# Attention phase: gather ring of eight slots, a four-slot reload ring, and a deeper software pipeline across the tensor, scalar and vector engines

A Trainium2 kernel in raw Bass, reviewed for correctness before it was run.

## The reference

~~~python
import numpy as np
import jax
import jax.numpy as jnp
def _softmax(x, axis=-1):
    return jax.nn.softmax(x, axis=axis)
def _gelu(x):
    return jax.nn.gelu(x, approximate=True)
def _silu(x):
    return jax.nn.silu(x)
def _sigmoid(x):
    return jax.nn.sigmoid(x)
def _layernorm(x, axis=-1, eps=1e-05):
    m = jnp.mean(x, axis=axis, keepdims=True)
    v = jnp.var(x, axis=axis, keepdims=True)
    return (x - m) / jnp.sqrt(v + eps)
def _scatter_add(tgt, idx, src, axis=0):
    return tgt.at[idx].add(src)
def _segment_sum(src, seg, n):
    return jax.ops.segment_sum(src, seg, n)
kernel_name = 'mk_gnn_preln_d2_gnn_r8_45853c'
def setup_inputs(seed: int=0):
    np.random.seed(seed)
    _w = jnp.asarray
    def _rec_inputs():
        import jax
        import jax.numpy as jnp
        _gk = jax.random.key(seed)
        x = -0.0005121 + 1.001 * jax.random.normal(jax.random.fold_in(_gk, 1), (6250, 64), jnp.float32)
        src = jax.random.randint(jax.random.fold_in(_gk, 2), (200000,), 0, 6250, jnp.int32)
        dst = jnp.minimum((6250 * jax.random.uniform(jax.random.fold_in(_gk, 3), (200000,)) ** 2.0).astype(jnp.int32), 49999)
        _o = jnp.argsort(dst, stable=True)
        src = src[_o]
        dst = dst[_o]
        edge_attr_64 = -8.16379e-05 + 0.999858 * jax.random.normal(jax.random.fold_in(_gk, 12), (200000, 64), jnp.float32)
        return (x, src, dst, edge_attr_64)
    x, src, dst, edge_attr_64 = _rec_inputs()
    def _L0_gnn_setup():
        import jax, jax.numpy as jnp
        import numpy as np
        N = 6250
        E = 100000
        DIN = 64
        DEMB = 64
        H = 4
        DH = DEMB // H
        DFFN = DIN
        SLOPE = 0.2
        key = jax.random.key(seed)
        ks = jax.random.split(key, 9)
        s = 0.05
        return {'node_attr': jax.random.normal(ks[0], (N, DIN), jnp.float32), 'edge_index': jax.random.randint(ks[1], (E, 2), 0, N, dtype=jnp.int32), 'Wl': jax.random.normal(ks[2], (DEMB, DIN), jnp.float32) * s, 'Wr': jax.random.normal(ks[3], (DEMB, DIN), jnp.float32) * s, 'att': jax.random.normal(ks[4], (1, H, DH), jnp.float32) * s, 'W1': jax.random.normal(ks[5], (DFFN, DEMB + DIN), jnp.float32) * s, 'b1': jnp.zeros((DFFN,), jnp.float32), 'W2': jax.random.normal(ks[6], (DEMB, DFFN), jnp.float32) * s, 'b2': jnp.zeros((DEMB,), jnp.float32)}
    _L0_gnn_all = _L0_gnn_setup()
    _L0_gnn_in = {k: v for k, v in _L0_gnn_all.items() if k in ('Wl', 'Wr', 'att', 'W1', 'b1', 'W2', 'b2')}
    del _L0_gnn_all
    def _L1_gnn_setup():
        import jax, jax.numpy as jnp
        import numpy as np
        N_NODES = 12500
        N_EDGES = 200000
        EMB = 64
        BN_EPS = 1e-05
        key = jax.random.key(seed)
        ks = jax.random.split(key, 8)
        node_feats = jax.random.normal(ks[0], (N_NODES, EMB), dtype=jnp.float32)
        edge_feats = jax.random.normal(ks[1], (N_EDGES, EMB), dtype=jnp.float32)
        src = jax.random.randint(ks[2], (N_EDGES,), 0, N_NODES, dtype=jnp.int32)
        dst = jax.random.randint(ks[3], (N_EDGES,), 0, N_NODES, dtype=jnp.int32)
        lim1 = 1.0 / np.sqrt(EMB)
        lim2 = 1.0 / np.sqrt(2 * EMB)
        W1 = jax.random.uniform(ks[4], (EMB, 2 * EMB), minval=-lim1, maxval=lim1, dtype=jnp.float32)
        b1 = jax.random.uniform(ks[5], (2 * EMB,), minval=-lim1, maxval=lim1, dtype=jnp.float32)
        W2 = jax.random.uniform(ks[6], (2 * EMB, EMB), minval=-lim2, maxval=lim2, dtype=jnp.float32)
        b2 = jax.random.uniform(ks[7], (EMB,), minval=-lim2, maxval=lim2, dtype=jnp.float32)
        bn_gamma = jnp.ones((EMB,), dtype=jnp.float32)
        bn_beta = jnp.zeros((EMB,), dtype=jnp.float32)
        return {'node_feats': node_feats, 'edge_feats': edge_feats, 'src': src, 'dst': dst, 'W1': W1, 'b1': b1, 'W2': W2, 'b2': b2, 'bn_gamma': bn_gamma, 'bn_beta': bn_beta}
    _L1_gnn_all = _L1_gnn_setup()
    _L1_gnn_in = {k: v for k, v in _L1_gnn_all.items() if k in ('W1', 'b1', 'W2', 'b2', 'bn_gamma', 'bn_beta')}
    del _L1_gnn_all
    return {'x': x, 'src': src, 'dst': dst, 'edge_attr_64': edge_attr_64, 'L0_gnn_Wl': _L0_gnn_in['Wl'], 'L0_gnn_Wr': _L0_gnn_in['Wr'], 'L0_gnn_att': _L0_gnn_in['att'], 'L0_gnn_W1': _L0_gnn_in['W1'], 'L0_gnn_b1': _L0_gnn_in['b1'], 'L0_gnn_W2': _L0_gnn_in['W2'], 'L0_gnn_b2': _L0_gnn_in['b2'], 'L1_gnn_W1': _L1_gnn_in['W1'], 'L1_gnn_b1': _L1_gnn_in['b1'], 'L1_gnn_W2': _L1_gnn_in['W2'], 'L1_gnn_b2': _L1_gnn_in['b2'], 'L1_gnn_bn_gamma': _L1_gnn_in['bn_gamma'], 'L1_gnn_bn_beta': _L1_gnn_in['bn_beta']}
def reference(x, src, dst, edge_attr_64, L0_gnn_Wl, L0_gnn_Wr, L0_gnn_att, L0_gnn_W1, L0_gnn_b1, L0_gnn_W2, L0_gnn_b2, L1_gnn_W1, L1_gnn_b1, L1_gnn_W2, L1_gnn_b2, L1_gnn_bn_gamma, L1_gnn_bn_beta):
    import jax
    import jax.numpy as jnp
    def _L0_gnn_ref(node_attr, edge_index, Wl, Wr, att, W1, b1, W2, b2):
        import jax, jax.numpy as jnp
        import numpy as np
        N = 6250
        E = 100000
        DIN = 64
        DEMB = 64
        H = 4
        DH = DEMB // H
        DFFN = DIN
        SLOPE = 0.2
        ngl = (node_attr @ Wl.T).reshape(N, H, DH)
        ngr = (node_attr @ Wr.T).reshape(N, H, DH)
        idx = jnp.concatenate([edge_index, edge_index[:, ::-1]], axis=0)
        src, dst = (idx[:, 0], idx[:, 1])
        gl = ngl[src]
        gr = ngr[dst]
        score = (att * jax.nn.leaky_relu(gl + gr, SLOPE)).sum(-1)
        m = jax.ops.segment_max(score, src, num_segments=N)
        ex = jnp.exp(score - m[src])
        denom = jax.ops.segment_sum(ex, src, num_segments=N)
        alpha = ex / (denom[src] + 1e-16)
        out = jax.ops.segment_sum(gr * alpha[:, :, None], src, num_segments=N)
        out = out.reshape(N, H * DH)
        h = jnp.concatenate([out, node_attr], axis=1)
        h = jax.nn.gelu(h @ W1.T + b1, approximate=False)
        return h @ W2.T + b2
    def _L1_gnn_ref(node_feats, edge_feats, src, dst, W1, b1, W2, b2, bn_gamma, bn_beta):
        import jax, jax.numpy as jnp
        import numpy as np
        N_NODES = 12500
        N_EDGES = 200000
        EMB = 64
        BN_EPS = 1e-05
        n_nodes = node_feats.shape[0]
        msg = node_feats[src] + edge_feats
        agg = jax.ops.segment_sum(msg, dst, num_segments=n_nodes)
        h = jax.nn.relu(agg @ W1 + b1) @ W2 + b2
        mean = jnp.mean(h, axis=0)
        var = jnp.mean(jnp.square(h - mean), axis=0)
        h = (h - mean) * jax.lax.rsqrt(var + BN_EPS) * bn_gamma + bn_beta
        return h
    edge_index_t = jnp.stack([src, dst], axis=1)
    h = jnp.maximum(_layernorm(x, axis=-1), 0.0)
    x = x + _L0_gnn_ref(h, edge_index_t, L0_gnn_Wl, L0_gnn_Wr, L0_gnn_att, L0_gnn_W1, L0_gnn_b1, L0_gnn_W2, L0_gnn_b2)
    h = jnp.maximum(_layernorm(x, axis=-1), 0.0)
    x = x + _L1_gnn_ref(h, edge_attr_64, src, dst, L1_gnn_W1, L1_gnn_b1, L1_gnn_W2, L1_gnn_b2, L1_gnn_bn_gamma, L1_gnn_bn_beta)
    return x
_drawn_inputs = setup_inputs
def setup_inputs(seed=0):
    import zlib
    import numpy as np
    out = dict(_drawn_inputs(seed))
    spreads = {'L0_gnn_b1': (0.0, 0.1),
     'L0_gnn_b2': (0.0, 0.1),
     'L1_gnn_bn_gamma': (1.0, 0.2),
     'L1_gnn_bn_beta': (0.0, 0.1)}
    factors = {'L0_gnn_Wl': 64.0,
     'L0_gnn_Wr': 2.783,
     'L0_gnn_att': 34.984,
     'L1_gnn_b1': 8.0,
     'L1_gnn_b2': 64.0}
    for name, (base, spread) in spreads.items():
        noise = np.random.default_rng([zlib.crc32(name.encode()), seed]).standard_normal(out[name].shape)
        drawn = base * np.exp(spread * noise) if base else spread * noise
        out[name] = jnp.asarray(drawn.astype(out[name].dtype))
    for name, factor in factors.items():
        out[name] = (out[name] * factor).astype(out[name].dtype)
    return out
~~~

## The kernel before

This version passed the check below.

Parts that the change does not touch are left out, as marked.

~~~python
from contextlib import ExitStack
import numpy as np
import concourse.bass as bass
from concourse import mybir
F32 = mybir.dt.float32
BF16 = mybir.dt.bfloat16
I32 = mybir.dt.int32
ALU = mybir.AluOpType
ACT = mybir.ActivationFunctionType
AX = mybir.AxisListType
P = 128
N, E, D = 6250, 200000, 64
HEADS = 4
DH = D // HEADS
SLOPE = 0.2
LN_EPS = 1e-5
BN_EPS = 1e-5
BLOCKS = -(-N // P)
LAST = N - (BLOCKS - 1) * P
EDGE_TILES = 8
EDGE_GROUP = EDGE_TILES * P
EDGE_GROUPS = -(-E // EDGE_GROUP)
FULL_EDGES = (EDGE_GROUPS - 1) * EDGE_GROUP
TAIL_PARTS = (E - FULL_EDGES) // EDGE_TILES
EDGE_COLS = EDGE_GROUPS * EDGE_TILES
FULL_COLS = EDGE_COLS - EDGE_TILES
GROUP_TILES = 4
GROUP = GROUP_TILES * P
LOG_P, LOG_ROW = 7, 12
ROW = 1 << LOG_ROW
SORT_LOG = LOG_P + LOG_ROW
NODE_BITS = 13
NODE_MASK = (1 << NODE_BITS) - 1
KEY_BIT = 1 << (2 * NODE_BITS + 1)
NO_KEY = float(np.array([KEY_BIT | ((1 << 2 * NODE_BITS) - 1)], np.int32).view(np.float32)[0])
CHUNKS = 4
CHUNK_ROWS = 32
GROUPS = 832
assert GROUPS * GROUP >= 2 * E + BLOCKS * (GROUP - 1) and GROUPS * GROUP <= 1 << SORT_LOG
TILES = GROUPS * GROUP_TILES
CHUNK_GROUPS = GROUPS // CHUNKS
CHUNK_TILES = TILES // CHUNKS
ROW_TILES = CHUNK_TILES // CHUNK_ROWS
SCAN = ROW_TILES * P
PAD = 4 * GROUP_TILES
FAR = 8192.0
BIG = 1e30
ACCW = DH + 1
SHIFT = 16384
def at_least(eng, sem, value):
    if isinstance(value, int) and value <= 0:
        return
    eng.wait_ge(sem, value)
def load_blocks(eng, tile, dram, sem):
    full = (BLOCKS - 1) * P
    eng.dma_start(tile[:, 0:BLOCKS - 1, :], dram[0:full, :].rearrange("(b p) f -> p b f", p=P)).then_inc(sem, 16)
    eng.dma_start(tile[0:LAST, BLOCKS - 1, :], dram[full:N, :]).then_inc(sem, 16)
def store_blocks(eng, dram, tile, sem):
    full = (BLOCKS - 1) * P
    eng.dma_start(dram[0:full, :].rearrange("(b p) f -> p b f", p=P), tile[:, 0:BLOCKS - 1, :]).then_inc(sem, 16)
    eng.dma_start(dram[full:N, :], tile[0:LAST, BLOCKS - 1, :]).then_inc(sem, 16)
class Chain:
    def __init__(self, eng, sem):
        self.eng, self.sem, self.n = eng, sem, 0
    def link(self, ins):
        self.n += 1
        ins.then_inc(self.sem, 1)
        self.eng.wait_ge(self.sem, self.n)
class Memory:
    pass
def layernorm_steps(m, chain, dve, x, h, square, s_var, s_std, turn):
    chain.link(nc_reduce(dve, m.mean[:, :], x[:, :, :]))
    chain.link(dve.tensor_scalar(m.mean[:, :], m.mean[:, :], 1.0 / D, None, ALU.mult))
# ... lines 74 to 77 left out
    dve.tensor_scalar(m.var[:, :], m.var[:, :], 1.0 / D, LN_EPS, ALU.mult, ALU.add).then_inc(s_var, 1)
    dve.wait_ge(s_std, turn)
    chain.link(dve.reciprocal(m.rstd[:, :], m.rstd[:, :]))
    chain.link(dve.tensor_tensor(m.mean[:, :], m.rstd[:, :], m.rstd[:, :], ALU.mult))
# ... lines 82 to 88 left out
def build(nc, t, out, stop=None):
    with ExitStack() as whole:
        m = Memory()
        m.nc, m.t, m.out = nc, t, out
        def sb(name, shape, dt, ctx=whole):
            return ctx.enter_context(nc.sbuf_tensor(name, shape, dt))
        def sem(name):
            return whole.enter_context(nc.semaphore(name))
        m.sb, m.sem = sb, sem
        m.bank = [whole.enter_context(nc.psum_tensor(f"bank{i}", [P, 512], F32)) for i in range(8)]
        m.gr_table = nc.dram_tensor("gr_table", (N, D), F32).ap()
        m.h2_table = nc.dram_tensor("h2_table", (N, D), F32).ap()
        m.gr_rows = nc.dram_tensor("gr_rows", (GROUPS, P, GROUP_TILES * D), F32).ap()
# ... lines 102 to 113 left out
        m.w2t = sb("w2t", [D, D], F32)
        m.b2_l0 = sb("b2_l0", [P, D], F32)
        m.w1_l1 = sb("w1_l1", [D, 2 * D], F32)
        m.b1_l1 = sb("b1_l1", [2 * D, 1], F32)
        m.w2_l1 = sb("w2_l1", [2 * D, D], F32)
        m.cols_l1 = sb("cols_l1", [D, 3], F32)
        m.mean = sb("mean", [P, BLOCKS], F32)
        m.var = sb("var", [P, BLOCKS], F32)
        m.rstd = sb("rstd", [P, BLOCKS], F32)
        m.blk_i = sb("blk_i", [1, GROUPS], I32)
        m.blk_f = sb("blk_f", [1, GROUPS], F32)
        m.acc = sb("acc", [P, BLOCKS, HEADS * ACCW], F32)
        layer0, keys_ctx = (whole.enter_context(ExitStack()) for _ in range(2))
        m.gl_parts = sb("gl_parts", [P, BLOCKS, 3 * D], BF16, layer0)
        m.place = sb("place", [P, TILES + PAD], F32, layer0)
        m.row_of = sb("row_of", [P, TILES + PAD], I32, layer0)
        m.pen = sb("pen", [P, TILES], BF16, layer0)
        m.keys = [sb("keys0", [P, ROW], F32, keys_ctx), sb("keys1", [P, ROW], F32, keys_ctx)]
        with ExitStack() as ctx:
            prepare(m, ctx)
        if stop == "prepare":
            return m
        with ExitStack() as ctx:
            final = sort(m, ctx)
        if stop == "sort":
# ... lines 139 to 160 left out
def prepare(m, ctx):
# ... lines 162 to 202 left out
    with nc.Block() as block:
# ... lines 204 to 215 left out
        @block.scalar
        def _(act):
            for dram, tile in (
                (t["L0_gnn_Wl"], w_l0[:, 0, :]), (t["L0_gnn_Wr"], w_l0[:, 1, :]),
# ... lines 220 to 228 left out
            ):
                act.dma_start(tile, dram).then_inc(s_weights, 16)
            act.wait_ge(s_var0, 1)
            nc.scalar.activation(m.rstd[:, :], m.var[:, :], ACT.Sqrt).then_inc(s_std0, 1)
            for r, (b, n) in enumerate(rounds):
                act.wait_ge(s_ht_ps, r + 1)
                if r >= 2:
                    act.wait_ge(s_lr_ps, r - 1)
                nc.scalar.copy(ht[r % 2][:, 0:n * P], bank[r % 2][0:D, 0:n * P]).then_inc(s_ht, 1)
                act.wait_ge(s_lr_ps, r + 1)
                terms = bank[2 + r % 2][:, 0:n * P].rearrange("p (b w f) -> p b w f", w=2, f=D)
                nc.scalar.copy(gl[:, b:b + n, :], terms[:, :, 0, :])
                nc.scalar.copy(gr[:, b:b + n, :], terms[:, :, 1, :]).then_inc(s_lr, 1)
        @block.gpsimd
        def _(pool):
# ... lines 244 to 292 left out
        def _(dve):
# ... lines 294 to 346 left out
            c.link(dve.tensor_single_scalar(unused[:, :, :], unused[:, :, :], (1 << 2 * NODE_BITS) - 1, ALU.bitwise_and))
            pads = m.keys[0][:, 2 * EDGE_COLS:2 * EDGE_COLS + BLOCKS * GROUP_TILES].bitcast(I32)
            c.link(dve.tensor_tensor(pads.rearrange("p (b i) -> p b i", i=GROUP_TILES), unused[:, :, :],
                                     pad_key[:, :].unsqueeze(2).to_broadcast([P, BLOCKS, GROUP_TILES]), ALU.bitwise_or))
            dve.wait_ge(s_end_ps, 1)
            c.link(dve.tensor_copy(end_col[:, :], bank[6][0:BLOCKS, 0:1]))
            dve.tensor_scalar(past[:, :], iota_group[:, :], end_col[:, 0:1], None, ALU.is_ge).then_inc(s_past, 1)
            dve.wait_ge(s_past_ps, 1)
            half = GROUPS // 2
            for i in range(2):
                c.link(dve.tensor_scalar(m.blk_f[:, i * half:(i + 1) * half], bank[6 + i][0:1, 0:half],
                                         float(BLOCKS - 1), None, ALU.min))
            c.link(dve.tensor_copy(m.blk_i[:, :], m.blk_f[:, :]))
def sort(m, ctx):
    nc, sb, sem, bank = m.nc, m.sb, m.sem, m.bank
    bits = sb("bits", [P, LOG_P], I32, ctx)
    sign = sb("sign", [P, LOG_P + 1], F32, ctx)
    turn = sb("turn", [P, LOG_P + 1], F32, ctx)
    s_num = sem("s_num")
    s_chain = sem("s_sort_dve")
    s_ready = sem("s_sort_ready")
    s_tr = sem("s_sort_tr")
# ... lines 369 to 373 left out
    with nc.Block() as block:
# ... lines 375 to 440 left out
        @block.scalar
        def _(act):
            for n in range(turns):
                for k in range(0, banks, 2):
                    act.wait_ge(s_tr, n * banks + k + 1)
                    nc.scalar.copy(m.keys[1 - held[n]][:, 512 * k:512 * (k + 1)], bank[k][:, :]).then_inc(s_act, 1)
    return m.sorted_in
def decode(m, ctx, final):
# ... lines 449 to 465 left out
    with nc.Block() as block:
# ... lines 467 to 483 left out
        @block.scalar
        def _(act):
            for n in range(2):
                for k in range(8):
                    act.wait_ge(s_tr, 8 * n + k + 1)
                    squares4 = bank[k][:, :].rearrange("p (j r) -> p j r", j=4)[:, :, 0:rows]
                    if n == 0:
                        nc.scalar.copy(tile_view(key_t, k), squares4).then_inc(s_moved, 1)
                    else:
                        nc.scalar.mul(tile_view(m.pen, k), squares4, -BIG).then_inc(s_moved, 1)
        @block.vector
        def _(dve):
# ... lines 496 to 507 left out
            dve.wait_ge(s_moved, 8)
            key = key_t[:, :].bitcast(I32)
            pad_t, place = seg_i[:, 0:TILES], spare[:, 0:TILES].bitcast(I32)
            c.link(dve.tensor_single_scalar(pad_t, key, NODE_MASK, ALU.bitwise_and))
            c.link(dve.tensor_scalar(m.row_of[:, 0:TILES], pad_t, float(N - 1), None, ALU.min))
            c.link(dve.tensor_scalar(m.place[:, 0:TILES], pad_t, float(NODE_MASK), FAR, ALU.is_equal, ALU.mult))
            c.link(dve.tensor_scalar(place, key, NODE_BITS, P - 1, ALU.logical_shift_right, ALU.bitwise_and))
            c.link(dve.tensor_tensor(m.place[:, 0:TILES], m.place[:, 0:TILES], place, ALU.add))
            dve.memset(m.place[:, TILES:TILES + PAD], 0.0)
            c.link(dve.memset(m.row_of[:, TILES:TILES + PAD], 0))
def attention(m, ctx):
    nc, sb, sem, bank = m.nc, m.sb, m.sem, m.bank
    U = 4
    steps = CHUNK_GROUPS // U
    GW = GROUP_TILES * D
    PAIRS = GROUP_TILES * HEADS
    rows = [sb(f"rows{k}", [P, GROUP_TILES, D], F32, ctx) for k in range(U)]
    rows2 = [sb(f"rows_again{k}", [P, GROUP_TILES, D], F32, ctx) for k in range(U)]
    stage = [sb(f"stage{k}", [P, GROUP_TILES], I32, ctx) for k in range(U)]
    hot = [sb(f"hot{k}", [P, GROUP_TILES, P], BF16, ctx) for k in range(2)]
    hot_t = [sb(f"hot_t{k}", [P, GROUP_TILES * P], BF16, ctx) for k in range(2)]
    hot2 = [sb(f"hot_sum{k}", [P, GROUP_TILES, P], F32, ctx) for k in range(2)]
    z = sb("z", [P, GROUP_TILES, D], F32, ctx)
    leaky = sb("leaky", [P, GROUP_TILES, D], F32, ctx)
    weighed = sb("weighed", [P, GROUP_TILES, D], F32, ctx)
    terms = [sb(f"terms{k}", [P, PAIRS, ACCW], F32, ctx) for k in range(2)]
    scores = sb("scores", [P, CHUNK_TILES, HEADS], F32, ctx)
    weights = sb("weights", [P, CHUNK_TILES, HEADS], F32, ctx)
# ... lines 536 to 547 left out
    link = sb("link", [1, P], F32, ctx)
    again = sb("again", [1, HEADS + 1], F32, ctx)
    again_all = sb("again_all", [P, HEADS + 1], F32, ctx)
    is_node = sb("is_node", [P, BLOCKS], F32, ctx)
    factor = sb("factor", [P, BLOCKS, HEADS], F32, ctx)
    s_staged = sem("s_staged")
    s_pool = sem("s_pool")
    s_gath = [sem(f"s_gath{k}") for k in range(U)]
    s_store = [sem(f"s_store{k}") for k in range(U)]
    s_load = [sem(f"s_load{k}") for k in range(U)]
    s_hot = sem("s_hot")
    s_hot_ps = sem("s_hot_ps")
    s_hot_t = sem("s_hot_t")
    s_left = sem("s_left")
    s_z, s_leaky, s_weighed = sem("s_z"), sem("s_leaky"), sem("s_weighed")
    s_score = sem("s_score")
    s_dve_wait = sem("s_dve_wait")
    s_hot2, s_terms = sem("s_hot2"), sem("s_terms")
    s_sum_ps = sem("s_sum_ps")
    s_acc = sem("s_acc")
    s_chain = sem("s_att_dve")
    s_sorted_scores, s_sorted_pens = sem("s_sorted_scores"), sem("s_sorted_pens")
    s_fill = sem("s_fill")
    s_score_s, s_pen_s = sem("s_score_s"), sem("s_pen_s")
    s_edge, s_edge_ps = sem("s_edge"), sem("s_edge_ps")
    s_arg, s_exp = sem("s_arg"), sem("s_exp")
    s_again_arg, s_again = sem("s_again_arg"), sem("s_again")
    s_back = sem("s_back")
    s_weights_act, s_weights_dve = sem("s_weights_act"), sem("s_weights_dve")
    fills = [(g, min(4, ROW_TILES - g)) for g in range(0, ROW_TILES, 4)]
    n_fills = len(fills)
    act_fills = (n_fills + 1) // 2
    edges_before = [0]
    for c in range(CHUNKS):
        edges_before.append(edges_before[-1] + (4 if c == 0 else 6))
    def loop(eng, c, body):
        first = 0
        if c <= 1:
            body(c, 0)
            first = 1
        with eng.Fori(first, steps) as i:
            body(c, i)
    def score_group(c, i, k):
        return c * CHUNK_GROUPS + U * i + k
    def sum_group(c, i, k):
        return (c - 1) * CHUNK_GROUPS + U * i + k
    with nc.Block() as block:
        @block.gpsimd
        def _(pool):
            def body(c, i):
                for k in range(U):
                    use = c * steps + i
                    q = score_group(c, i, k)
                    at_least(pool, s_store[k], use * 16)
                    at_least(pool, s_z, q - U + 1)
                    pool.wait_ge(s_staged, q + 1)
                    pool.sem_inc(s_pool, 1)
                    for g in range(GROUP_TILES):
                        pool.indirect_dma_start(rows[k][:, g, :], None, m.gr_table[:, :],
                                                bass.IndirectOffsetOnAxis(stage[k][:, g:g + 1], 0)).then_inc(s_gath[k], 16)
            for c in range(CHUNKS):
                loop(pool, c, body)
        @block.sync
        def _(sp):
            def body(c, i):
                for k in range(U):
                    if c >= 1:
                        at_least(sp, s_terms, sum_group(c, i, k) - U + 1)
                        sp.dma_start(rows2[k][:, :, :].rearrange("p g f -> p (g f)"),
                                     m.gr_rows[bass.ds(sum_group(c, i, k), 1), :, :].rearrange("q p f -> p (q f)")
                                     ).then_inc(s_load[k], 16)
                    if c < CHUNKS:
                        sp.wait_ge(s_gath[k], (c * steps + i + 1) * 16 * GROUP_TILES)
                        sp.dma_start(m.gr_rows[bass.ds(score_group(c, i, k), 1), :, :].rearrange("q p f -> p (q f)"),
                                     rows[k][:, :, :].rearrange("p g f -> p (g f)")).then_inc(s_store[k], 16)
            for c in range(CHUNKS + 1):
                loop(sp, c, body)
                for k in range(U):
                    sp.wait_ge(s_store[k], min(c + 1, CHUNKS) * steps * 16)
        @block.tensor
        def _(pe):
            def body(c, i):
                for k in range(U):
                    q, r = score_group(c, i, k), sum_group(c, i, k)
                    if c < CHUNKS:
                        blk = pe.value_load(m.blk_i[0:1, bass.ds(q, 1)], min_val=0, max_val=BLOCKS - 1)
                        pe.wait_ge(s_hot_t, q + 1)
                        at_least(pe, s_z, q - 1)
                        for g in range(GROUP_TILES):
                            for part in range(3):
                                last = pe.matmul(bank[2 + k % 2][:, g * D:(g + 1) * D], hot_t[k % 2][:, g * P:(g + 1) * P],
                                                 m.gl_parts[:, bass.ds(blk, 1), part * D:(part + 1) * D].rearrange("p b f -> p (b f)"),
                                                 start=part == 0, stop=part == 2)
                        last.then_inc(s_left, 1)
                        turn(q + 1, (k + 1) % 2)
                    if c >= 1:
                        pe.wait_ge(s_hot2, r + 1)
                        pe.wait_ge(s_terms, r + 1)
                        at_least(pe, s_acc, r - 1)
                        for g in range(GROUP_TILES):
                            last = pe.matmul(bank[4 + k % 2][:, 0:HEADS * ACCW], hot2[k % 2][:, g, :],
                                             terms[k % 2][:, g * HEADS:(g + 1) * HEADS, :].rearrange("p h w -> p (h w)"),
                                             start=g == 0, stop=g == GROUP_TILES - 1)
                        last.then_inc(s_sum_ps, 1)
            def turn(q, slot):
                pe.wait_ge(s_hot, q + 1)
                at_least(pe, s_hot_t, q - 1)
                turned = bank[slot][:, :].bitcast(BF16)
                for g in range(GROUP_TILES):
                    last = pe.transpose(turned[:, g * P:(g + 1) * P], hot[slot][:, g, :], m.ident_bf[:, :])
                last.then_inc(s_hot_ps, 1)
            def scan(c):
                e = edges_before[c] + max(c - 1, 0)
                pe.wait_ge(s_sorted_scores, c + 1)
# ... lines 662 to 696 left out
                for j, (g0, n) in enumerate(fills):
                    if j >= 2:
                        if j % 2:
                            pe.wait_ge(s_weights_dve, c * (n_fills - act_fills) + j // 2)
                        else:
                            pe.wait_ge(s_weights_act, c * act_fills + j // 2)
                    for g in range(n):
                        last = pe.transpose(bank[6 + j % 2][:, g * P:(g + 1) * P],
                                            score_s[:, (g0 + g) * P:(g0 + g + 1) * P], m.ident[:, :])
                    last.then_inc(s_back, 1)
            turn(0, 0)
            for c in range(CHUNKS + 1):
                loop(pe, c, body)
                if c < CHUNKS:
                    scan(c)
        def weights_by_tile(g0, n):
            return weights[:, :, :].rearrange("p (r g) h -> p g r h", g=ROW_TILES)[:, g0:g0 + n]
        @block.scalar
        def _(act):
            def body(c, i):
                for k in range(U):
                    q = score_group(c, i, k)
                    at_least(act, s_left, q - 1)
                    act.wait_ge(s_hot_ps, q + 1)
                    nc.scalar.copy(hot_t[k % 2][:, :], bank[k % 2][:, :].bitcast(BF16)[:, 0:GROUP_TILES * P]
                                   ).then_inc(s_hot_t, 1)
            for c in range(CHUNKS):
                loop(act, c, body)
                act.wait_ge(s_score, (c + 1) * CHUNK_GROUPS)
                nc.scalar.copy(top[:, :].rearrange("p (g r h) -> p g r h", g=ROW_TILES, h=HEADS),
                               scores[:, :, :].rearrange("p (r g) h -> p g r h", g=ROW_TILES)
                               ).then_inc(s_sorted_scores, 1)
                for j, (g0, n) in enumerate(fills):
                    act.wait_ge(s_fill, 2 * (c * n_fills + j) + 1)
                    nc.scalar.copy(score_s[:, g0 * P:(g0 + n) * P], bank[6][:, 0:n * P]).then_inc(s_score_s, 1)
                if c:
                    act.wait_ge(s_again_arg, c)
                    nc.scalar.activation(again[:, 0:HEADS], again[:, 0:HEADS], ACT.Exp).then_inc(s_again, 1)
                act.wait_ge(s_arg, c + 1)
                nc.scalar.activation(score_s[:, :], score_s[:, :], ACT.Exp).then_inc(s_exp, 1)
                for j, (g0, n) in enumerate(fills):
                    if j % 2 == 0:
                        act.wait_ge(s_back, c * n_fills + j + 1)
                        nc.scalar.copy(weights_by_tile(g0, n),
                                       bank[6][:, 0:n * P].rearrange("p (g r h) -> p g r h", g=n, h=HEADS)
                                       ).then_inc(s_weights_act, 1)
        @block.vector
        def _(dve):
            chain = Chain(dve, s_chain)
            att = m.att[:, :].unsqueeze(1).to_broadcast([P, GROUP_TILES, D])
            places = m.iota_row[:, :].unsqueeze(1).to_broadcast([P, GROUP_TILES, P])
            def hot_of(out, q):
                at = m.place[:, bass.ds(q * GROUP_TILES, GROUP_TILES)].unsqueeze(2).to_broadcast([P, GROUP_TILES, P])
                return dve.tensor_tensor(out[:, :, :], places, at, ALU.is_equal)
            def stage_of(k, q):
                return dve.tensor_scalar(stage[k][:, :], m.row_of[:, bass.ds(q * GROUP_TILES, GROUP_TILES)], 0.0, None,
                                         ALU.add)
            def body(c, i):
                for k in range(U):
                    q, r = score_group(c, i, k), sum_group(c, i, k)
                    use = c * steps + i
                    if c < CHUNKS:
                        dve.wait_ge(s_left, q + 1)
                        dve.wait_ge(s_gath[k], (use + 1) * 16 * GROUP_TILES)
                        dve.tensor_tensor(z[:, :, :], bank[2 + k % 2][:, 0:GW].rearrange("p (g f) -> p g f", f=D),
                                          rows[k][:, :, :], ALU.add).then_inc(s_z, 1)
                    if c >= 1:
                        at_least(dve, s_sum_ps, r - 1)
                        hot_of(hot2[k % 2], r).then_inc(s_hot2, 1)
                    if c < CHUNKS:
                        dve.wait_ge(s_z, q + 1)
                        dve.scalar_tensor_tensor(leaky[:, :, :], z[:, :, :], SLOPE, z[:, :, :], ALU.mult,
                                                 ALU.max).then_inc(s_leaky, 1)
                    if c >= 1:
                        weight = weights[:, bass.ds((U * i + k) * GROUP_TILES, GROUP_TILES), :].rearrange("p g h -> p (g h)")
                        dve.wait_ge(s_load[k], (use - steps + 1) * 16)
                        dve.tensor_tensor(terms[k % 2][:, :, 0:DH],
                                          rows2[k][:, :, :].rearrange("p g (h f) -> p (g h) f", f=DH),
                                          weight.unsqueeze(2).to_broadcast([P, PAIRS, DH]), ALU.mult)
                        dve.tensor_copy(terms[k % 2][:, :, DH:ACCW], weight.unsqueeze(2)).then_inc(s_terms, 1)
                    if c < CHUNKS:
                        dve.wait_ge(s_leaky, q + 1)
                        dve.tensor_tensor(weighed[:, :, :], leaky[:, :, :], att, ALU.mult).then_inc(s_weighed, 1)
                        dve.wait_ge(s_hot_ps, q)
                        hot_of(hot[(k + 1) % 2], q + 1).then_inc(s_hot, 1)
                        at_least(dve, s_gath[(k + 3) % U], (use + (k > 0)) * 16 * GROUP_TILES)
                        stage_of((k + 3) % U, q + 3).then_inc(s_staged, 1)
                        dve.wait_ge(s_weighed, q + 1)
                        dve.sem_inc(s_dve_wait, 1)
                        nc_reduce(dve, scores[:, bass.ds((U * i + k) * GROUP_TILES, GROUP_TILES), :].rearrange("p g h -> p (g h)"),
                                  weighed[:, :, :].rearrange("p g (h f) -> p (g h) f", f=DH)).then_inc(s_score, 1)
                    if c >= 1:
                        blk = dve.value_load(m.blk_i[0:1, bass.ds(r, 1)], min_val=0, max_val=BLOCKS - 1)
                        sums = m.acc[:, bass.ds(blk, 1), :].rearrange("p b w -> p (b w)")
                        at_least(dve, s_acc, r)
                        dve.wait_ge(s_sum_ps, r + 1)
                        dve.tensor_tensor(sums, sums, bank[4 + k % 2][:, 0:HEADS * ACCW], ALU.add).then_inc(s_acc, 1)
            def scan(c):
                pens = m.pen[:, c * CHUNK_TILES:(c + 1) * CHUNK_TILES].rearrange("p (r g) -> p g r", g=ROW_TILES)
                dve.tensor_copy(pen_cols.rearrange("p (g r h) -> p g r h", g=ROW_TILES, h=HEADS),
                                pens.unsqueeze(3).to_broadcast([P, ROW_TILES, CHUNK_ROWS, HEADS])
                                ).then_inc(s_sorted_pens, 1)
                for j, (g0, n) in enumerate(fills):
                    dve.wait_ge(s_fill, 2 * (c * n_fills + j) + 2)
                    dve.tensor_copy(pen_s[:, g0 * P:(g0 + n) * P], bank[7][:, :].bitcast(BF16)[:, 0:n * P]
                                    ).then_inc(s_pen_s, 1)
# ... lines 803 to 868 left out
                                        ).then_inc(s_weights_dve, 1)
                dve.wait_ge(s_weights_dve, (c + 1) * (n_fills - act_fills))
                dve.wait_ge(s_weights_act, (c + 1) * act_fills)
            chain.link(dve.memset(m.acc[:, :, :], 0.0))
            dve.memset(pen_s[:, SCAN:SCAN + 1], 0.0)
            dve.memset(ahead[:, :], -BIG)
            dve.memset(back[:, :], -BIG)
            dve.memset(back_in[:, :], -BIG)
            chain.link(dve.memset(link[:, :], -BIG))
            hot_of(hot[0], 0).then_inc(s_hot, 1)
            for k in range(3):
                stage_of(k, k).then_inc(s_staged, 1)
            for c in range(CHUNKS + 1):
                loop(dve, c, body)
                if c < CHUNKS:
                    scan(c)
def attention_nodes(m, ctx):
    nc, sb, sem, bank = m.nc, m.sb, m.sem, m.bank
    share = sb("share", [P, BLOCKS * HEADS], F32, ctx)
    mixed = sb("mixed", [P, BLOCKS, D], F32, ctx)
    mixed_t = [sb(f"mixed_t{i}", [D, 512], F32, ctx) for i in range(2)]
    normed_t = [sb(f"normed_t{i}", [D, 512], F32, ctx) for i in range(2)]
    hidden_t = [sb(f"hidden_t{i}", [D, 512], F32, ctx) for i in range(2)]
    s_x = sem("s_x_again")
# ... lines 893 to 900 left out
    with nc.Block() as block:
# ... lines 902 to 931 left out
        @block.scalar
        def _(act):
            for r, (b, n) in enumerate(rounds):
                act.wait_ge(s_in_ps, r + 1)
                nc.scalar.copy(mixed_t[r % 2][:, 0:n * P], bank[0][0:D, 0:n * P]).then_inc(s_in, 1)
                nc.scalar.copy(normed_t[r % 2][:, 0:n * P], bank[1][0:D, 0:n * P]).then_inc(s_in, 1)
                act.wait_ge(s_hid_ps, r + 1)
                if r >= 2:
                    act.wait_ge(s_out_ps, r - 1)
                nc.scalar.activation(hidden_t[r % 2][:, 0:n * P], bank[2 + r % 2][0:D, 0:n * P], ACT.Gelu,
                                     bias=m.b1_l0[:, :]).then_inc(s_hid, 1)
            act.wait_ge(s_var, 1)
            nc.scalar.activation(m.rstd[:, :], m.var[:, :], ACT.Sqrt).then_inc(s_std, 1)
        @block.vector
# ... lines 946 to 965 left out
def messages(m, ctx):
# ... lines 967 to 994 left out
    last_i = EDGE_GROUPS // 2 - 1
    def loop(eng, body):
        body(0)
        with eng.Fori(1, last_i) as i:
            body(i)
        body(last_i)
    def steps_of(eng, g):
        first = eng.value_load(step_of[0:1, bass.ds(g, 1)], min_val=0, max_val=BLOCKS * EDGE_GROUPS)
        end = eng.value_load(step_of[0:1, bass.ds(g + 1, 1)], min_val=0, max_val=BLOCKS * EDGE_GROUPS)
        return eng.Fori(first, end)
    with nc.Block() as block:
        @block.gpsimd
        def _(pool):
# ... lines 1008 to 1010 left out
            pool.partition_all_reduce(spans[:, :, :].rearrange("p a g -> p (a g)"),
                                      span[:, :, :].rearrange("p a g -> p (a g)"), P,
                                      bass.bass_isa.ReduceOp.max).then_inc(s_spans, 1)
            def body(i):
                for k in range(2):
                    g = 2 * i + k
                    at_least(pool, s_done, g - 1)
                    pool.wait_ge(s_staged, g + 1)
                    pool.sem_inc(s_pool, 1)
                    for e in range(EDGE_TILES):
                        pool.indirect_dma_start(rows[k][:, e, :], None, m.h2_table[:, :],
                                                bass.IndirectOffsetOnAxis(stage[k][:, e:e + 1], 0)).then_inc(s_gath[k], 16)
            loop(pool, body)
        @block.sync
        def _(sp):
            full = attrs[0:FULL_EDGES, :].rearrange("(g p t) f -> g p (t f)", p=P, t=EDGE_TILES)
            tail = attrs[FULL_EDGES:E, :].rearrange("(p t) f -> p (t f)", t=EDGE_TILES)
            def body(i):
                for k in range(2):
                    g = 2 * i + k
# ... lines 1031 to 1033 left out
                    else:
                        sp.dma_start(edge[k][:, :, :].rearrange("p t f -> p (t f)"),
                                     full[bass.ds(g, 1), :, :].rearrange("g p f -> p (g f)")).then_inc(s_edge[k], 16)
            loop(sp, body)
        @block.tensor
        def _(pe):
            pe.wait_ge(s_tables, 1)
            def body(i):
                for k in range(2):
                    with steps_of(pe, 2 * i + k) as r:
                        pe.wait_ge(s_hot, r + 1)
                        for e in range(EDGE_TILES):
                            last = pe.matmul(bank[0][:, 0:D], hot[:, e, :], rows[k][:, e, :], start=e == 0,
                                             stop=e == EDGE_TILES - 1)
                        last.then_inc(s_sum_ps, 1)
            loop(pe, body)
        @block.vector
        def _(dve):
            c = Chain(dve, s_chain)
            def stage_of(k, g):
                return dve.tensor_scalar(stage[k][:, :], m.src[:, bass.ds(g * EDGE_TILES, EDGE_TILES)], 0.0, None, ALU.add)
            stage_of(0, 0).then_inc(s_staged, 1)
            dve.memset(m.agg[:, :, :], 0.0).then_inc(s_agg, 1)
            c.link(dve.memset(minus[:, FULL_COLS:EDGE_COLS], -float(P * BLOCKS)))
# ... lines 1058 to 1079 left out
            dve.wait_ge(s_nodes, 1)
            def body(i):
                for k in range(2):
                    g = 2 * i + k
                    if not (isinstance(g, int) and g == EDGE_GROUPS - 1):
                        at_least(dve, s_gath[1 - k], (i + k) * 16 * EDGE_TILES)
                        stage_of(1 - k, g + 1).then_inc(s_staged, 1)
                    dve.wait_ge(s_edge[k], (i + 1) * 16)
                    dve.wait_ge(s_gath[k], (i + 1) * 16 * EDGE_TILES)
                    dve.tensor_tensor(rows[k][:, :, :], rows[k][:, :, :], edge[k][:, :, :], ALU.add).then_inc(s_message, 1)
                    moved = dve.value_load(shift[0:1, bass.ds(g, 1)], min_val=SHIFT - BLOCKS * EDGE_GROUPS,
                                           max_val=SHIFT + BLOCKS)
                    with steps_of(dve, g) as r:
# ... lines 1093 to 1095 left out
                        dve.tensor_tensor(hot[:, :, :], nodes[:, bass.ds(blk * P, P)].unsqueeze(1).to_broadcast(
                            [P, EDGE_TILES, P]), to, ALU.is_equal).then_inc(s_hot, 1)
                        dve.wait_ge(s_agg, r + 1)
                        dve.wait_ge(s_sum_ps, r + 1)
                        sums = m.agg[:, bass.ds(blk, 1), :].rearrange("p b f -> p (b f)")
                        dve.tensor_tensor(sums, sums, bank[0][:, 0:D], ALU.add).then_inc(s_agg, 1)
                    dve.engine_nop().then_inc(s_done, 1)
            loop(dve, body)
def message_nodes(m, ctx):
# ... lines 1105 to 1122 left out
    with nc.Block() as block:
# ... lines 1124 to 1149 left out
        @block.scalar
        def _(act):
            for r, (b, n) in enumerate(rounds):
                act.wait_ge(s_in_ps, r + 1)
                nc.scalar.copy(agg_t[r % 2][:, 0:n * P], bank[r % 2][0:D, 0:n * P]).then_inc(s_in, 1)
                act.wait_ge(s_hid_ps, r + 1)
                nc.scalar.activation(hidden_t[r % 2][:, 0:n * P], bank[2 + r % 2][:, 0:n * P], ACT.Relu,
                                     bias=m.b1_l1[:, :]).then_inc(s_hid, 1)
                act.wait_ge(s_y_ps, r + 1)
                nc.scalar.activation(y[:, b * P:(b + n) * P], bank[4 + r % 2][0:D, 0:n * P], ACT.Identity,
                                     bias=m.cols_l1[:, 0:1]).then_inc(s_y, 1)
            act.wait_ge(s_var, 1)
            nc.scalar.activation(stats[:, 2:3], stats[:, 1:2], ACT.Sqrt).then_inc(s_std, 1)
        @block.vector
# ... lines 1164 to 1192 left out
_INS = ['x', 'src', 'dst', 'edge_attr_64', 'L0_gnn_Wl', 'L0_gnn_Wr', 'L0_gnn_att', 'L0_gnn_W1', 'L0_gnn_b1',
        'L0_gnn_W2', 'L0_gnn_b2', 'L1_gnn_W1', 'L1_gnn_b1', 'L1_gnn_W2', 'L1_gnn_b2', 'L1_gnn_bn_gamma',
        'L1_gnn_bn_beta']
def kernel(**inputs):
# ... lines 1197 to 1200 left out
    for name in _INS:
        a = np.ascontiguousarray(inputs[name])
        arrays[f"in_{name}"] = a
        t[name] = nc.dram_tensor(f"in_{name}", a.shape, mybir.dt.from_np(a.dtype), kind="ExternalInput").ap()
    out = nc.dram_tensor("out_0", (N, D), F32, kind="ExternalOutput").ap()
# ... lines 1206 to 1209 left out
~~~

## The change

The change lets row gathers run further ahead by giving `rows` and `stage` eight slots, while the reload ring `rows2` stays at four through `V`. The tensor engine computes the left product of group q+1 and the one-hot transpose of group q+2 during group q. The vector engine adds the segment sum of group r-1 one step late, so that engines wait less on one another. Index padding and one extra `blk_i` entry cover the lookahead past the last group, and the separate `s_hot2` semaphore is dropped because `s_terms` follows it on the same engine.

~~~diff
--- before.py
+++ after.py
@@ -41,9 +41,9 @@
 CHUNK_GROUPS = GROUPS // CHUNKS
 CHUNK_TILES = TILES // CHUNKS
 ROW_TILES = CHUNK_TILES // CHUNK_ROWS
 SCAN = ROW_TILES * P
-PAD = 4 * GROUP_TILES
+PAD = 8 * GROUP_TILES
 FAR = 8192.0
 BIG = 1e30
 ACCW = DH + 1
 SHIFT = 16384
@@ -119,9 +119,9 @@
         m.cols_l1 = sb("cols_l1", [D, 3], F32)
         m.mean = sb("mean", [P, BLOCKS], F32)
         m.var = sb("var", [P, BLOCKS], F32)
         m.rstd = sb("rstd", [P, BLOCKS], F32)
-        m.blk_i = sb("blk_i", [1, GROUPS], I32)
+        m.blk_i = sb("blk_i", [1, GROUPS + 1], I32)
         m.blk_f = sb("blk_f", [1, GROUPS], F32)
         m.acc = sb("acc", [P, BLOCKS, HEADS * ACCW], F32)
         layer0, keys_ctx = (whole.enter_context(ExitStack()) for _ in range(2))
         m.gl_parts = sb("gl_parts", [P, BLOCKS, 3 * D], BF16, layer0)
@@ -355,9 +355,10 @@
             half = GROUPS // 2
             for i in range(2):
                 c.link(dve.tensor_scalar(m.blk_f[:, i * half:(i + 1) * half], bank[6 + i][0:1, 0:half],
                                          float(BLOCKS - 1), None, ALU.min))
-            c.link(dve.tensor_copy(m.blk_i[:, :], m.blk_f[:, :]))
+            dve.memset(m.blk_i[:, GROUPS:GROUPS + 1], 0)
+            c.link(dve.tensor_copy(m.blk_i[:, 0:GROUPS], m.blk_f[:, :]))
 def sort(m, ctx):
     nc, sb, sem, bank = m.nc, m.sb, m.sem, m.bank
     bits = sb("bits", [P, LOG_P], I32, ctx)
     sign = sb("sign", [P, LOG_P + 1], F32, ctx)
@@ -516,14 +517,15 @@
             dve.memset(m.place[:, TILES:TILES + PAD], 0.0)
             c.link(dve.memset(m.row_of[:, TILES:TILES + PAD], 0))
 def attention(m, ctx):
     nc, sb, sem, bank = m.nc, m.sb, m.sem, m.bank
-    U = 4
+    U = 8
+    V = 4
     steps = CHUNK_GROUPS // U
     GW = GROUP_TILES * D
     PAIRS = GROUP_TILES * HEADS
     rows = [sb(f"rows{k}", [P, GROUP_TILES, D], F32, ctx) for k in range(U)]
-    rows2 = [sb(f"rows_again{k}", [P, GROUP_TILES, D], F32, ctx) for k in range(U)]
+    rows2 = [sb(f"rows_again{k}", [P, GROUP_TILES, D], F32, ctx) for k in range(V)]
     stage = [sb(f"stage{k}", [P, GROUP_TILES], I32, ctx) for k in range(U)]
     hot = [sb(f"hot{k}", [P, GROUP_TILES, P], BF16, ctx) for k in range(2)]
     hot_t = [sb(f"hot_t{k}", [P, GROUP_TILES * P], BF16, ctx) for k in range(2)]
     hot2 = [sb(f"hot_sum{k}", [P, GROUP_TILES, P], F32, ctx) for k in range(2)]
@@ -553,17 +555,17 @@
     s_staged = sem("s_staged")
     s_pool = sem("s_pool")
     s_gath = [sem(f"s_gath{k}") for k in range(U)]
     s_store = [sem(f"s_store{k}") for k in range(U)]
-    s_load = [sem(f"s_load{k}") for k in range(U)]
+    s_load = [sem(f"s_load{k}") for k in range(V)]
     s_hot = sem("s_hot")
     s_hot_ps = sem("s_hot_ps")
     s_hot_t = sem("s_hot_t")
     s_left = sem("s_left")
     s_z, s_leaky, s_weighed = sem("s_z"), sem("s_leaky"), sem("s_weighed")
     s_score = sem("s_score")
     s_dve_wait = sem("s_dve_wait")
-    s_hot2, s_terms = sem("s_hot2"), sem("s_terms")
+    s_terms = sem("s_terms")
     s_sum_ps = sem("s_sum_ps")
     s_acc = sem("s_acc")
     s_chain = sem("s_att_dve")
     s_sorted_scores, s_sorted_pens = sem("s_sorted_scores"), sem("s_sorted_pens")
@@ -580,13 +582,10 @@
     edges_before = [0]
     for c in range(CHUNKS):
         edges_before.append(edges_before[-1] + (4 if c == 0 else 6))
     def loop(eng, c, body):
-        first = 0
-        if c <= 1:
-            body(c, 0)
-            first = 1
-        with eng.Fori(first, steps) as i:
+        body(c, 0)
+        with eng.Fori(1, steps) as i:
             body(c, i)
     def score_group(c, i, k):
         return c * CHUNK_GROUPS + U * i + k
     def sum_group(c, i, k):
@@ -611,12 +610,12 @@
         def _(sp):
             def body(c, i):
                 for k in range(U):
                     if c >= 1:
-                        at_least(sp, s_terms, sum_group(c, i, k) - U + 1)
-                        sp.dma_start(rows2[k][:, :, :].rearrange("p g f -> p (g f)"),
+                        at_least(sp, s_terms, sum_group(c, i, k) - V + 1)
+                        sp.dma_start(rows2[k % V][:, :, :].rearrange("p g f -> p (g f)"),
                                      m.gr_rows[bass.ds(sum_group(c, i, k), 1), :, :].rearrange("q p f -> p (q f)")
-                                     ).then_inc(s_load[k], 16)
+                                     ).then_inc(s_load[k % V], 16)
                     if c < CHUNKS:
                         sp.wait_ge(s_gath[k], (c * steps + i + 1) * 16 * GROUP_TILES)
                         sp.dma_start(m.gr_rows[bass.ds(score_group(c, i, k), 1), :, :].rearrange("q p f -> p (q f)"),
                                      rows[k][:, :, :].rearrange("p g f -> p (g f)")).then_inc(s_store[k], 16)
@@ -629,27 +628,29 @@
             def body(c, i):
                 for k in range(U):
                     q, r = score_group(c, i, k), sum_group(c, i, k)
                     if c < CHUNKS:
-                        blk = pe.value_load(m.blk_i[0:1, bass.ds(q, 1)], min_val=0, max_val=BLOCKS - 1)
-                        pe.wait_ge(s_hot_t, q + 1)
-                        at_least(pe, s_z, q - 1)
-                        for g in range(GROUP_TILES):
-                            for part in range(3):
-                                last = pe.matmul(bank[2 + k % 2][:, g * D:(g + 1) * D], hot_t[k % 2][:, g * P:(g + 1) * P],
-                                                 m.gl_parts[:, bass.ds(blk, 1), part * D:(part + 1) * D].rearrange("p b f -> p (b f)"),
-                                                 start=part == 0, stop=part == 2)
-                        last.then_inc(s_left, 1)
-                        turn(q + 1, (k + 1) % 2)
+                        left(q + 1, (k + 1) % 2)
                     if c >= 1:
-                        pe.wait_ge(s_hot2, r + 1)
                         pe.wait_ge(s_terms, r + 1)
                         at_least(pe, s_acc, r - 1)
                         for g in range(GROUP_TILES):
                             last = pe.matmul(bank[4 + k % 2][:, 0:HEADS * ACCW], hot2[k % 2][:, g, :],
                                              terms[k % 2][:, g * HEADS:(g + 1) * HEADS, :].rearrange("p h w -> p (h w)"),
                                              start=g == 0, stop=g == GROUP_TILES - 1)
                         last.then_inc(s_sum_ps, 1)
+                    if c < CHUNKS:
+                        turn(q + 2, k % 2)
+            def left(q, slot):
+                blk = pe.value_load(m.blk_i[0:1, bass.ds(q, 1)], min_val=0, max_val=BLOCKS - 1)
+                pe.wait_ge(s_hot_t, q + 1)
+                at_least(pe, s_z, q - 1)
+                for g in range(GROUP_TILES):
+                    for part in range(3):
+                        last = pe.matmul(bank[2 + slot][:, g * D:(g + 1) * D], hot_t[slot][:, g * P:(g + 1) * P],
+                                         m.gl_parts[:, bass.ds(blk, 1), part * D:(part + 1) * D].rearrange("p b f -> p (b f)"),
+                                         start=part == 0, stop=part == 2)
+                last.then_inc(s_left, 1)
             def turn(q, slot):
                 pe.wait_ge(s_hot, q + 1)
                 at_least(pe, s_hot_t, q - 1)
                 turned = bank[slot][:, :].bitcast(BF16)
@@ -704,23 +705,28 @@
                         last = pe.transpose(bank[6 + j % 2][:, g * P:(g + 1) * P],
                                             score_s[:, (g0 + g) * P:(g0 + g + 1) * P], m.ident[:, :])
                     last.then_inc(s_back, 1)
             turn(0, 0)
+            turn(1, 1)
+            left(0, 0)
             for c in range(CHUNKS + 1):
                 loop(pe, c, body)
                 if c < CHUNKS:
                     scan(c)
         def weights_by_tile(g0, n):
             return weights[:, :, :].rearrange("p (r g) h -> p g r h", g=ROW_TILES)[:, g0:g0 + n]
         @block.scalar
         def _(act):
+            def move_hot(q, slot):
+                at_least(act, s_left, q - 1)
+                act.wait_ge(s_hot_ps, q + 1)
+                nc.scalar.copy(hot_t[slot][:, :], bank[slot][:, :].bitcast(BF16)[:, 0:GROUP_TILES * P]
+                               ).then_inc(s_hot_t, 1)
             def body(c, i):
                 for k in range(U):
-                    q = score_group(c, i, k)
-                    at_least(act, s_left, q - 1)
-                    act.wait_ge(s_hot_ps, q + 1)
-                    nc.scalar.copy(hot_t[k % 2][:, :], bank[k % 2][:, :].bitcast(BF16)[:, 0:GROUP_TILES * P]
-                                   ).then_inc(s_hot_t, 1)
+                    move_hot(score_group(c, i, k) + 2, k % 2)
+            for q in range(2):
+                move_hot(q, q)
             for c in range(CHUNKS):
                 loop(act, c, body)
                 act.wait_ge(s_score, (c + 1) * CHUNK_GROUPS)
                 nc.scalar.copy(top[:, :].rearrange("p (g r h) -> p g r h", g=ROW_TILES, h=HEADS),
@@ -761,37 +767,39 @@
                         dve.tensor_tensor(z[:, :, :], bank[2 + k % 2][:, 0:GW].rearrange("p (g f) -> p g f", f=D),
                                           rows[k][:, :, :], ALU.add).then_inc(s_z, 1)
                     if c >= 1:
                         at_least(dve, s_sum_ps, r - 1)
-                        hot_of(hot2[k % 2], r).then_inc(s_hot2, 1)
+                        hot_of(hot2[k % 2], r)
                     if c < CHUNKS:
                         dve.wait_ge(s_z, q + 1)
                         dve.scalar_tensor_tensor(leaky[:, :, :], z[:, :, :], SLOPE, z[:, :, :], ALU.mult,
                                                  ALU.max).then_inc(s_leaky, 1)
                     if c >= 1:
                         weight = weights[:, bass.ds((U * i + k) * GROUP_TILES, GROUP_TILES), :].rearrange("p g h -> p (g h)")
-                        dve.wait_ge(s_load[k], (use - steps + 1) * 16)
+                        dve.wait_ge(s_load[k % V], ((use - steps) * (U // V) + k // V + 1) * 16)
                         dve.tensor_tensor(terms[k % 2][:, :, 0:DH],
-                                          rows2[k][:, :, :].rearrange("p g (h f) -> p (g h) f", f=DH),
+                                          rows2[k % V][:, :, :].rearrange("p g (h f) -> p (g h) f", f=DH),
                                           weight.unsqueeze(2).to_broadcast([P, PAIRS, DH]), ALU.mult)
                         dve.tensor_copy(terms[k % 2][:, :, DH:ACCW], weight.unsqueeze(2)).then_inc(s_terms, 1)
                     if c < CHUNKS:
                         dve.wait_ge(s_leaky, q + 1)
                         dve.tensor_tensor(weighed[:, :, :], leaky[:, :, :], att, ALU.mult).then_inc(s_weighed, 1)
-                        dve.wait_ge(s_hot_ps, q)
-                        hot_of(hot[(k + 1) % 2], q + 1).then_inc(s_hot, 1)
-                        at_least(dve, s_gath[(k + 3) % U], (use + (k > 0)) * 16 * GROUP_TILES)
-                        stage_of((k + 3) % U, q + 3).then_inc(s_staged, 1)
+                        dve.wait_ge(s_hot_ps, q + 1)
+                        hot_of(hot[k % 2], q + 2).then_inc(s_hot, 1)
+                        at_least(dve, s_gath[(k - 1) % U], (use + (k > 0)) * 16 * GROUP_TILES)
+                        stage_of((k - 1) % U, q + U - 1).then_inc(s_staged, 1)
                         dve.wait_ge(s_weighed, q + 1)
                         dve.sem_inc(s_dve_wait, 1)
                         nc_reduce(dve, scores[:, bass.ds((U * i + k) * GROUP_TILES, GROUP_TILES), :].rearrange("p g h -> p (g h)"),
                                   weighed[:, :, :].rearrange("p g (h f) -> p (g h) f", f=DH)).then_inc(s_score, 1)
-                    if c >= 1:
-                        blk = dve.value_load(m.blk_i[0:1, bass.ds(r, 1)], min_val=0, max_val=BLOCKS - 1)
-                        sums = m.acc[:, bass.ds(blk, 1), :].rearrange("p b w -> p (b w)")
-                        at_least(dve, s_acc, r)
-                        dve.wait_ge(s_sum_ps, r + 1)
-                        dve.tensor_tensor(sums, sums, bank[4 + k % 2][:, 0:HEADS * ACCW], ALU.add).then_inc(s_acc, 1)
+                    if c >= 1 and not (isinstance(i, int) and i == 0 and k == 0):
+                        accumulate(r - 1, (k - 1) % 2)
+            def accumulate(r, slot):
+                blk = dve.value_load(m.blk_i[0:1, bass.ds(r, 1)], min_val=0, max_val=BLOCKS - 1)
+                sums = m.acc[:, bass.ds(blk, 1), :].rearrange("p b w -> p (b w)")
+                at_least(dve, s_acc, r)
+                dve.wait_ge(s_sum_ps, r + 1)
+                dve.tensor_tensor(sums, sums, bank[4 + slot][:, 0:HEADS * ACCW], ALU.add).then_inc(s_acc, 1)
             def scan(c):
                 pens = m.pen[:, c * CHUNK_TILES:(c + 1) * CHUNK_TILES].rearrange("p (r g) -> p g r", g=ROW_TILES)
                 dve.tensor_copy(pen_cols.rearrange("p (g r h) -> p g r h", g=ROW_TILES, h=HEADS),
                                 pens.unsqueeze(3).to_broadcast([P, ROW_TILES, CHUNK_ROWS, HEADS])
@@ -874,13 +882,17 @@
             dve.memset(ahead[:, :], -BIG)
             dve.memset(back[:, :], -BIG)
             dve.memset(back_in[:, :], -BIG)
             chain.link(dve.memset(link[:, :], -BIG))
-            hot_of(hot[0], 0).then_inc(s_hot, 1)
-            for k in range(3):
+            for k in range(U - 1):
                 stage_of(k, k).then_inc(s_staged, 1)
+            for q in range(2):
+                hot_of(hot[q], q).then_inc(s_hot, 1)
             for c in range(CHUNKS + 1):
                 loop(dve, c, body)
+                if c >= 1:
+                    accumulate(c * CHUNK_GROUPS - 1, (U - 1) % 2)
+                    dve.wait_ge(s_acc, c * CHUNK_GROUPS)
                 if c < CHUNKS:
                     scan(c)
 def attention_nodes(m, ctx):
     nc, sb, sem, bank = m.nc, m.sb, m.sem, m.bank
~~~

## The check

The check is the build for the chip, then a run in the instruction-level simulator with its race detector on. The run must end, and the outputs must be finite and agree with the reference within bounds. The ways it can end:

A. it passes
B. a data race: two accesses to the same memory (SBUF, PSUM or DRAM) that nothing orders, a PSUM bank conflict among them
C. a semaphore race: a wait that different increments can meet, or an increment or clear that is not ordered with a wait and can change what the wait sees
D. deadlock or hang: instructions wait on each other for ever, whether the build finds the cycle, the simulator stops, or the run times out
E. NaN or inf turns up in an output or on the way
F. wrong values: finite, but they differ from the reference by more than the check allows
G. a read of memory that was never written or still holds another tile's data, or an access out of bounds
H. the build refuses the kernel: no space, an operand or instruction that the hardware rules do not allow, or a check of the builder such as low-precision accumulation
I. the chip stops the program with an error

## The review, before the run

Constants: `CHUNK_GROUPS` is 208 and `steps` is 26. Eight slots divide 208 exactly, so slot k always holds q mod 8.

**Gather ring.** Seven stages precede the loop, and step q stages group q+7 into slot (k-1)%8.
- The stage wait on `s_gath[(k - 1) % U]`, at `(use + (k > 0)) * 64`, is the completion of gather q-1, the slot's last reader. For q=0 it is skipped and slot 7 is fresh.
- The pool waits for store q-8 and for `s_z` at q-7, so `rows[k]` is free.
- A new gather on a semaphore needs a stage written after the previous full count was seen, so two rounds never mix.

**Reload ring.** The load of r waits for `s_terms >= r-3`, meaning terms of r-4 are done.
- The vector wait `((use - steps) * (U // V) + k // V + 1) * 16` equals (r//4+1)*16. For c=1, i=0, k=4 it is 32, the second load on `s_load[0]`.
- The next load on that semaphore is issued only after this wait.
- Chunk-end waits cover all eight `s_store` semaphores before reloads of that chunk begin.

**One-hot pipeline.** `s_hot` is 2 before the loop and q+3 after step q; `turn(q + 2, ...)` needs q+3.
- `hot[k % 2]` is rewritten after `s_hot_ps >= q+1`, when turn(q) has read it.
- `move_hot(q+2)` waits for left(q), the last reader of that `hot_t` slot, and for turn(q+2).
- `turn(q+2)` waits for `s_hot_t >= q+1`, so its bank has been copied out.

**Left product.** left(q+1) waits for `s_hot_t >= q+2` and `s_z >= q`; z(q-1) was the last reader of that bank. Moving and reading use opposite banks, which meets the bank-collision rule in the Trainium skill, "PSUM — Partial Sum Buffer".

**Sums.** `hot_of(hot2...)` no longer increments. PE waits on `s_terms`, which a later vector instruction raises. The unsignalled first write of `terms` already relied on this in the passing version.
- The `s_sum_ps >= r-1` wait still protects both `hot2` and `terms`.
- `accumulate(r - 1, (k - 1) % 2)` has the right bank parity, including k=0 in a loop trip (slot 1).
- Only the peeled first step skips it. The call after the loop adds group c*208-1 from bank 5, so each chunk adds 208 groups, and `s_acc` is waited for before `scan`.
- sum(r) needs `s_acc >= r-1`, supplied at vector step q-1 or by the call after the loop.

**Deadlock.** PE at step q runs left(q+1), sum(r), turn(q+2). Vector step q needs left(q), turn(q) and sum(r-1), all from earlier PE steps. The scalar engine finishes move(209) before it waits for the chunk's scores, and turn(209) precedes PE's `scan`. No cycle appears.

**Bounds.** The last stage reads group 838, columns 3352 to 3355, and `TILES + PAD` is 3360. The last one-hot reads group 833. left(832) reads `blk_i[832]`, which is memset to 0. The pads are memset in `decode`, so nothing unwritten is read.

**Resources.** `rows` grows by 4 KiB per partition, `place` and `row_of` by 64 bytes each. The semaphore count rises by 7. More unrolled `value_load` calls use more registers if these are never reclaimed. Free space is not visible, so a small build risk remains.

**Least trusted place.** left(208) now runs before `scan(0)`, and its result stays in `bank[2]` until z(208) afterwards. If the hidden edge steps of `scan` write `bank[2]`, z is wrong. The visible scan code uses only banks 6 and 7. Banks 0 and 1 are safe because `s_sorted_scores` comes after the copies.

Numerics: the same operations run in the same accumulation order.

Chances: A 75%, B 4%, C 2%, D 3%, E 1%, F 7%, G 1%, H 6%, I 1%.

Forecast: A.

## The result

The version passed the check.

## Which parts matter

Each of these was run through the same check:

- the change without its part at lines 565 to 618 (from `s_hot2, s_terms = sem("s_hot2"), sem("s_terms")`) of the kernel before: was refused by the build ("IndexError: list index out of range /   line 612, in attention: @block.sync /   line 626, in _: loop(sp, c, body)")
- the change without its part at lines 780 to 883 (from `dve.wait_ge(s_hot_ps, q)`) of the kernel before: deadlocked ("DeadlockException: Deadlock detected! / simulate(): machine quiescent with 14 timeline(s) still parked — deadlock: /   core 0 I-2253: parked on SemWait { wait: SyncWait { sync_type: semaphore, id: 135, ant_name: Some("s_staged"), wait_mode: sem_ge_imm, wait_value: Some(4), wait_reg: None }, receive_overhead_ns: 8 }")

## Why

The pass fits the counts: every lookahead that one engine assumes is supplied by another, from the first trip to the last. The two runs with a part left out test two of these agreements.

**Priming of the pipeline.** On the tensor engine the code order is `turn(0, 0)`, `turn(1, 1)`, `left(0, 0)`, then the loop. `turn(1, 1)` waits for `s_hot >= 2`. The new vector prologue raises `s_hot` twice and `s_staged` seven times before its first step.

The run without the vector part (lines 780 to 883) deadlocked. With those lines in their old form, the prologue raises `s_hot` once. The second increment stands in vector step 0, behind `dve.wait_ge(s_left, q + 1)`, which is a wait for `left(0, 0)`. That call stands behind `turn(1, 1)` on the tensor engine, so each waits for the other.

The parked pool wait on `s_staged` with value 4 follows from this. The old prologue stages three groups, and the fourth stage is also in the stuck vector step. The message prints only the pool's wait; the cycle behind it is read from the code.

**Reload ring of four under a loop of eight.** `rows2` and `s_load` have V = 4 entries, while k runs to 7. The run without the part at lines 565 to 618 kept `rows2[k]`, and the build stopped with "IndexError: list index out of range" under `loop(sp, c, body)`. By count, the first bad index is k = 4 in the trip c = 1, i = 0.

That stop came before any simulation, so it does not test the rest of the part. The bound `sum_group(c, i, k) - V + 1` holds the load of r until the terms of r-4 are done. With U in its place the load could overwrite a slot still to be read (not run).

The matching vector wait, `((use - steps) * (U // V) + k // V + 1) * 16`, equals (r//4 + 1) * 16. Without `k // V`, steps with k of 4 or more would accept the previous load (not run).

**Gather ring.** Step q stages group q+7 into slot (k-1)%8 after the full count of gather q-1. The pool waits for the store and the `z` of group q-8 before it refills `rows[k]`.

**Delayed sums.** In each chunk the peeled trip's k = 0 skips `accumulate`. The remaining 207 steps add one group each, and `accumulate(c * CHUNK_GROUPS - 1, (U - 1) % 2)` adds the last, which makes 208.

This needs `loop` to peel its first trip for every c from 1 to 4. Under the old peel (only `c <= 1`), the first step of chunks 2 to 4 would add the previous chunk's last group again (not run alone).

**Banks and one-hot slots.** left(q+1) writes the bank opposite to the one that z(q) reads, and waits for `s_z >= q`. `move_hot` waits for the left product that last read its slot. `hot_of(hot[k % 2], q + 2)` waits for the transpose of q.

**Dropped `s_hot2`.** The `hot2` write precedes the `tensor_copy` that raises `s_terms` on the same engine, and the tensor engine waits for that. The first write of `terms` was already covered this way in the version before, and the race detector accepted both.

**Past the end.** The last stage reads columns 3352 to 3355 of 3360. With the old PAD the width would be 3344. left(832) reads `blk_i[832]`, which is memset. Neither slip was run.

**Not settled.** Lines of `scan` are left out. The pass suggests that nothing there harms the result of left(208), which lies in `bank[2]` while `scan(0)` runs, but the printed code does not prove it. No run shows which single bound within the two parts was needed, nor whether the change is faster.

## On a chip

The tensor engine reads `hot2`, and part of `terms`, on a semaphore that only a later vector instruction raises. The Trainium skill, "PSUM — Partial Sum Buffer", says that the vector queue is strictly first-in first-out and that such increments fire when their own instruction completes. Nothing shown states that the earlier instructions' writes have landed by then, so a run on a chip would have to confirm it.

## The review in hindsight

The review chose A, and the version passed. What decided it was counting each pipeline stage against the waits of the other engines: "`s_hot` is 2 before the loop and q+3 after step q; `turn(q + 2, ...)` needs q+3", the reload count "equals (r//4+1)*16", and "each chunk adds 208 groups". The run without the vector part fits the first: with the old priming the machine deadlocks. With the old index of the reload ring the build stops, which shows that the ring's index had to change but does not test the reload count.

There is one real gap. The deadlock paragraph covers the steady state, "PE at step q runs left(q+1), sum(r), turn(q+2)", and the chunk end, but does not walk the start, where `turn(1, 1)` stands before `left(0, 0)`. That start is where the run with the vector part left out got stuck. The `s_hot` count stated earlier in the review meets the wait of `turn(1, 1)`, the one that run could not meet.

The place named as least trusted, `bank[2]` across `scan(0)`, did no harm that the check could see.

## What to carry to other kernels

When a software pipeline is deepened, count what each engine's prologue raises against the first waits of the others, in code order. In this kernel, deepening the tensor engine without the vector engine's matching part deadlocked. When a loop's unroll and a ring's depth become different numbers, check every index, free-slot bound and semaphore count for which of the two it should use; here one old index stopped the build.
